# Seeding the two store-completion semaphores and rebasing every wait on them

A Trainium2 kernel in raw Bass, reviewed for correctness before it was run.

## The reference

~~~python
import numpy as np
import jax
import jax.numpy as jnp
def _softmax(x, axis=-1):
    return jax.nn.softmax(x, axis=axis)
def _gelu(x):
    return jax.nn.gelu(x, approximate=True)
def _silu(x):
    return jax.nn.silu(x)
def _sigmoid(x):
    return jax.nn.sigmoid(x)
def _layernorm(x, axis=-1, eps=1e-05):
    m = jnp.mean(x, axis=axis, keepdims=True)
    v = jnp.var(x, axis=axis, keepdims=True)
    return (x - m) / jnp.sqrt(v + eps)
def _scatter_add(tgt, idx, src, axis=0):
    return tgt.at[idx].add(src)
def _segment_sum(src, seg, n):
    return jax.ops.segment_sum(src, seg, n)
kernel_name = 'mk_adj_resnorm_d2_adj_r2_bc7989'
def setup_inputs(seed: int=0):
    np.random.seed(seed)
    _w = jnp.asarray
    def _rec_inputs():
        import jax
        import jax.numpy as jnp
        _gk = jax.random.key(seed)
        x = -0.0005207 + 1.001 * jax.random.normal(jax.random.fold_in(_gk, 1), (8, 1024, 128), jnp.float32)
        _a = jax.random.bernoulli(jax.random.fold_in(_gk, 2), 0.00195312, (1024, 1024))
        _a = jnp.logical_or(_a, jnp.swapaxes(_a, -1, -2))
        _a = jnp.logical_or(_a, jnp.eye(1024, dtype=bool))
        adj = _a.astype(jnp.int32)
        return (x, adj)
    x, adj = _rec_inputs()
    def _L0_gnn_setup():
        import jax, jax.numpy as jnp
        import numpy as np
        import math
        CHUNK = 128
        NUM_HEADS = 4
        EPS = 1e-05
        key = jax.random.key(seed)
        ks = jax.random.split(key, 12)
        B, N, F = (4, 1024, 128)
        x = jax.random.normal(ks[0], (B, N, F), dtype=jnp.float32)
        adj_matrix = jax.random.randint(ks[1], (N, N), 0, 2, dtype=jnp.int32)
        s = 1.0 / math.sqrt(F)
        Wq = jax.random.normal(ks[2], (F, F), dtype=jnp.float32) * s
        bq = jnp.zeros((F,), dtype=jnp.float32)
        Wk = jax.random.normal(ks[3], (F, F), dtype=jnp.float32) * s
        bk = jnp.zeros((F,), dtype=jnp.float32)
        Wv = jax.random.normal(ks[4], (F, F), dtype=jnp.float32) * s
        bv = jnp.zeros((F,), dtype=jnp.float32)
        Wo = jax.random.normal(ks[5], (F, F), dtype=jnp.float32) * s
        bo = jnp.zeros((F,), dtype=jnp.float32)
        gamma = jnp.ones((F,), dtype=jnp.float32)
        beta = jnp.zeros((F,), dtype=jnp.float32)
        return {'x': x, 'adj_matrix': adj_matrix, 'Wq': Wq, 'bq': bq, 'Wk': Wk, 'bk': bk, 'Wv': Wv, 'bv': bv, 'Wo': Wo, 'bo': bo, 'gamma': gamma, 'beta': beta}
    _L0_gnn_all = _L0_gnn_setup()
    _L0_gnn_in = {k: v for k, v in _L0_gnn_all.items() if k in ('Wq', 'bq', 'Wk', 'bk', 'Wv', 'bv', 'Wo', 'bo', 'gamma', 'beta')}
    del _L0_gnn_all
    def _L1_gnn_setup():
        import jax, jax.numpy as jnp
        import numpy as np
        B, N, D_IN, D_OUT, H = (64, 256, 128, 128, 4)
        HD = D_OUT // H
        key = jax.random.key(seed)
        ks = jax.random.split(key, 10)
        x = jax.random.normal(ks[0], (B, N, D_IN), dtype=jnp.float32)
        adj = jax.random.randint(ks[1], (N, N), 0, 2, dtype=jnp.int32)
        adj = adj.at[jnp.arange(N), jnp.arange(N)].set(1)
        s_in = 1.0 / np.sqrt(D_IN)
        s_out = 1.0 / np.sqrt(D_OUT)
        wq = jax.random.uniform(ks[2], (D_OUT, D_IN), jnp.float32, -s_in, s_in)
        bq = jax.random.uniform(ks[3], (D_OUT,), jnp.float32, -s_in, s_in)
        wk = jax.random.uniform(ks[4], (D_OUT, D_IN), jnp.float32, -s_in, s_in)
        bk = jax.random.uniform(ks[5], (D_OUT,), jnp.float32, -s_in, s_in)
        wv = jax.random.uniform(ks[6], (D_OUT, D_IN), jnp.float32, -s_in, s_in)
        bv = jax.random.uniform(ks[7], (D_OUT,), jnp.float32, -s_in, s_in)
        wo = jax.random.uniform(ks[8], (D_OUT, D_OUT), jnp.float32, -s_out, s_out)
        bo = jax.random.uniform(ks[9], (D_OUT,), jnp.float32, -s_out, s_out)
        return {'x': x, 'adj': adj, 'wq': wq, 'bq': bq, 'wk': wk, 'bk': bk, 'wv': wv, 'bv': bv, 'wo': wo, 'bo': bo}
    _L1_gnn_all = _L1_gnn_setup()
    _L1_gnn_in = {k: v for k, v in _L1_gnn_all.items() if k in ('wq', 'bq', 'wk', 'bk', 'wv', 'bv', 'wo', 'bo')}
    del _L1_gnn_all
    return {'x': x, 'adj': adj, 'L0_gnn_Wq': _L0_gnn_in['Wq'], 'L0_gnn_bq': _L0_gnn_in['bq'], 'L0_gnn_Wk': _L0_gnn_in['Wk'], 'L0_gnn_bk': _L0_gnn_in['bk'], 'L0_gnn_Wv': _L0_gnn_in['Wv'], 'L0_gnn_bv': _L0_gnn_in['bv'], 'L0_gnn_Wo': _L0_gnn_in['Wo'], 'L0_gnn_bo': _L0_gnn_in['bo'], 'L0_gnn_gamma': _L0_gnn_in['gamma'], 'L0_gnn_beta': _L0_gnn_in['beta'], 'L1_gnn_wq': _L1_gnn_in['wq'], 'L1_gnn_bq': _L1_gnn_in['bq'], 'L1_gnn_wk': _L1_gnn_in['wk'], 'L1_gnn_bk': _L1_gnn_in['bk'], 'L1_gnn_wv': _L1_gnn_in['wv'], 'L1_gnn_bv': _L1_gnn_in['bv'], 'L1_gnn_wo': _L1_gnn_in['wo'], 'L1_gnn_bo': _L1_gnn_in['bo']}
def reference(x, adj, L0_gnn_Wq, L0_gnn_bq, L0_gnn_Wk, L0_gnn_bk, L0_gnn_Wv, L0_gnn_bv, L0_gnn_Wo, L0_gnn_bo, L0_gnn_gamma, L0_gnn_beta, L1_gnn_wq, L1_gnn_bq, L1_gnn_wk, L1_gnn_bk, L1_gnn_wv, L1_gnn_bv, L1_gnn_wo, L1_gnn_bo):
    import jax
    import jax.numpy as jnp
    def _L0_gnn_ref(x, adj_matrix, Wq, bq, Wk, bk, Wv, bv, Wo, bo, gamma, beta):
        import jax, jax.numpy as jnp
        import numpy as np
        import math
        CHUNK = 128
        NUM_HEADS = 4
        EPS = 1e-05
        B, N, Fin = x.shape
        H = NUM_HEADS
        Dout = Wq.shape[0]
        Dh = Dout // H
        Nc = N // CHUNK
        q = (x @ Wq.T + bq).reshape(B, N, H, Dh).transpose(0, 2, 1, 3)
        k = (x @ Wk.T + bk).reshape(B, N, H, Dh).transpose(0, 2, 1, 3)
        v = (x @ Wv.T + bv).reshape(B, N, H, Dh).transpose(0, 2, 1, 3)
        kc = k.reshape(B, H, Nc, CHUNK, Dh)
        vc = v.reshape(B, H, Nc, CHUNK, Dh)
        scores = jnp.einsum('bhnd,bhjcd->bhnjc', q, kc) / jnp.sqrt(jnp.asarray(Dh, dtype=q.dtype))
        scores = jnp.clip(scores, -10.0, 10.0)
        mask = adj_matrix.reshape(N, Nc, CHUNK)[None, None]
        scores = jnp.where(mask == 0, jnp.asarray(-10.0, scores.dtype), scores)
        attn = jax.nn.softmax(scores, axis=-1)
        ctx = jnp.einsum('bhnjc,bhjcd->bhnd', attn, vc)
        ctx = ctx.transpose(0, 2, 1, 3).reshape(B, N, Dout)
        out = ctx @ Wo.T + bo
        out = out + x
        mu = jnp.mean(out, axis=-1, keepdims=True)
        var = jnp.mean(jnp.square(out - mu), axis=-1, keepdims=True)
        out = (out - mu) * jax.lax.rsqrt(var + EPS) * gamma + beta
        return out
    def _L1_gnn_ref(x, adj, wq, bq, wk, bk, wv, bv, wo, bo):
        import jax, jax.numpy as jnp
        import numpy as np
        B, N, D_IN, D_OUT, H = (64, 256, 128, 128, 4)
        HD = D_OUT // H
        b, n, _ = x.shape
        q = (x @ wq.T + bq).reshape(b, n, H, HD).transpose(0, 2, 1, 3)
        k = (x @ wk.T + bk).reshape(b, n, H, HD).transpose(0, 2, 1, 3)
        v = (x @ wv.T + bv).reshape(b, n, H, HD).transpose(0, 2, 1, 3)
        scores = jnp.einsum('bhnd,bhmd->bhnm', q, k) / jnp.sqrt(jnp.float32(HD))
        scores = jnp.where(adj[None, None] == 0, -jnp.inf, scores)
        attn = jnp.nan_to_num(jax.nn.softmax(scores, axis=-1), nan=0.0)
        out = jnp.einsum('bhnm,bhmd->bhnd', attn, v)
        out = out.transpose(0, 2, 1, 3).reshape(b, n, D_OUT)
        return out @ wo.T + bo
    x = _layernorm(x + _L0_gnn_ref(x, adj, L0_gnn_Wq, L0_gnn_bq, L0_gnn_Wk, L0_gnn_bk, L0_gnn_Wv, L0_gnn_bv, L0_gnn_Wo, L0_gnn_bo, L0_gnn_gamma, L0_gnn_beta), axis=-1)
    x = _layernorm(x + _L1_gnn_ref(x, adj, L1_gnn_wq, L1_gnn_bq, L1_gnn_wk, L1_gnn_bk, L1_gnn_wv, L1_gnn_bv, L1_gnn_wo, L1_gnn_bo), axis=-1)
    return x
_drawn_inputs = setup_inputs
def setup_inputs(seed=0):
    import zlib
    import numpy as np
    out = dict(_drawn_inputs(seed))
    spreads = {'L0_gnn_bq': (0.0, 0.8),
     'L0_gnn_bk': (0.0, 2.0),
     'L0_gnn_bv': (0.0, 0.1),
     'L0_gnn_bo': (0.0, 0.294),
     'L0_gnn_gamma': (1.0, 0.2),
     'L0_gnn_beta': (0.0, 0.1)}
    factors = {'L1_gnn_bq': 8.0, 'L1_gnn_bk': 64.0}
    for name, (base, spread) in spreads.items():
        noise = np.random.default_rng([zlib.crc32(name.encode()), seed]).standard_normal(out[name].shape)
        drawn = base * np.exp(spread * noise) if base else spread * noise
        out[name] = jnp.asarray(drawn.astype(out[name].dtype))
    for name, factor in factors.items():
        out[name] = (out[name] * factor).astype(out[name].dtype)
    return out
~~~

## The kernel before

This version passed the check below.

~~~python
from collections import namedtuple
from contextlib import ExitStack
import concourse.bass as bass
from concourse import mybir
F32 = mybir.dt.float32
F32R = mybir.dt.float32r
BF16 = mybir.dt.bfloat16
I8 = mybir.dt.int8
I32 = mybir.dt.int32
ALU = mybir.AluOpType
ACT = mybir.ActivationFunctionType
AX_X = mybir.AxisListType.X
P = 128
HEADS = 4
HD = P // HEADS
RING = 8
STAGE = 4
CLIP = 10.0
MASKED = -1e30
EPS = 1e-5
UNITS = 32
PAIRS = 16
SETUP_USES = 4
DMA = 16
STACK_DMAS = 16
Batch = namedtuple("Batch", "layer par g b turn first at")
def uses_of(batch, prev, nxt):
    order = []
    if prev is not None:
        order += (["R1"] if prev.layer else []) + ["Wo1"]
    if nxt is not None:
        order += ["X0", "X1", "Q0", "Q1", "K0", "K1", "V0"]
    if batch is not None and batch.layer:
        order += ["R0"]
    if nxt is not None:
        order += ["V1"]
    if batch is not None:
        order += ["Wo0"]
    return order
def wait(eng, sem, n):
    if isinstance(n, int) and n <= 0:
        return
    eng.wait_ge(sem, n)
def wait_alone(eng, sem, n, passed):
    wait(eng, sem, n)
    if not isinstance(n, int):
        eng.sem_inc(passed, 1)
def adj_block_kernel(
    nc, x, adj, wq0, bq0, wk0, bk0, wv0, bv0, wo0, bo0, gamma, beta,
    wq1, bq1, wk1, bk1, wv1, bv1, wo1, bo1, out, x1_dram,
):
    B, N, F = x.shape
    T = N // P
    assert F == P and T == 8 and B == 8
    SCALE = float(HD) ** -0.5
    HALF = N // 2
    x_view = x.rearrange("b (t p) f -> b p t f", p=P)
    x1_view = x1_dram.rearrange("b (t p) f -> b p t f", p=P)
    out_view = out.rearrange("b (t p) f -> b p t f", p=P)
    def one(view, b):
        return view[bass.ds(b, 1)].rearrange("o p t f -> (o p) t f")
    with ExitStack() as ctx:
        def sb(name, shape, dt=F32):
            return ctx.enter_context(nc.sbuf_tensor(name, shape, dt))
        def sem(name):
            return ctx.enter_context(nc.semaphore(name))
        clip_mask = sb("clip_mask", [P, T, N], I8)
        bias_mask = sb("bias_mask", [P, T, N], BF16)
        has_edge = sb("has_edge", [P, T])
        q_stack = [sb(f"q_stack{i}", [P, HEADS, N], F32R) for i in range(2)]
        k_stack = [sb(f"k_stack{i}", [P, HEADS, N], F32R) for i in range(2)]
        v_tok = [sb(f"v_tok{i}", [P, T, P]) for i in range(2)]
        stage = sb("stage", [P, STAGE, N])
        ring = sb("ring", [P, RING, N])
        x_in = sb("x_in", [P, T, P])
        x_t = sb("x_t", [P, N])
        hi = {"Q": sb("q_hi", [P, N], F32R), "K": sb("k_hi", [P, N], F32R)}
        lo = {"Q": sb("q_lo", [P, N], F32R), "K": sb("k_lo", [P, N], F32R)}
        x_res = sb("x_res", [P, T, P])
        x_bo = sb("x_bo", [P, T, P])
        y = [sb(f"y{i}", [P, T, P]) for i in range(2)]
        b_rows = y[1][0:1, :, :].rearrange("p t f -> p (t f)")
        norm_row = sb("norm_row", [P, 2, HALF])
        scaled = sb("scaled", [P, 2, HALF])
        ctx_t = sb("ctx_t", [P, 2, HALF])
        w_t = sb("w_t", [P, 2, 4, P])
        b_cols = sb("b_cols", [P, 4])
        b_all = sb("b_all", [P, 6, P])
        ident = sb("ident", [P, P])
        ident_bf = sb("ident_bf", [P, P], BF16)
        ones = sb("ones", [P, P])
        row_max = sb("row_max", [P, 2, UNITS])
        row_sum = sb("row_sum", [P, 2, UNITS])
        inv_sum = sb("inv_sum", [P, 16])
        stats = sb("stats", [P, T, 6])
        moments = sb("moments", [P, T, 2])
        rstd = sb("rstd", [P, T])
        power = sb("power", [P, T])
        score = ctx.enter_context(nc.psum_tensor("score", [P, 2, N], F32))
        acc = ctx.enter_context(nc.psum_tensor("acc", [P, 3, HALF], F32))
        work = ctx.enter_context(nc.psum_tensor("work", [P, HALF], F32))
        consts_made = sem("consts_made")
        weights_loaded = sem("weights_loaded")
        adj_loaded = sem("adj_loaded")
        setup_done = sem("setup_done")
        mask_biased = sem("mask_biased")
        mask_turned = sem("mask_turned")
        mask_clipped = sem("mask_clipped")
        xin_loaded = sem("xin_loaded")
        xres_loaded = sem("xres_loaded")
        q_stacked = sem("q_stacked")
        k_stacked = sem("k_stacked")
        stored = [sem(f"stored{i}") for i in range(2)]
        work_ready = sem("work_ready")
        work_read = sem("work_read")
        hi_ready = sem("hi_ready")
        xbo_ready = sem("xbo_ready")
        l0_scores = sem("l0_scores")
        l0_clipped = sem("l0_clipped")
        l0_exped = sem("l0_exped")
        l0_sums = sem("l0_sums")
        l0_ctx = sem("l0_ctx")
        l0_lned = sem("l0_lned")
        l0_inv = sem("l0_inv")
        l0_scaled = sem("l0_scaled")
        l0_summed = sem("l0_summed")
        l1_scores = sem("l1_scores")
        l1_masked = sem("l1_masked")
        l1_exped = sem("l1_exped")
        l1_turned = sem("l1_turned")
        l1_copied0 = sem("l1_copied0")
        l1_copied1 = sem("l1_copied1")
        l1_ctx = sem("l1_ctx")
        l1_recip = sem("l1_recip")
        l1_inv = sem("l1_inv")
        l1_expanded = sem("l1_expanded")
        l1_normed = sem("l1_normed")
        stats_made = sem("stats_made")
        moments_made = sem("moments_made")
        ln_steps = sem("ln_steps")
        waits_passed = {e: sem(f"waits_passed_{e}") for e in ("sp", "dve", "pool")}
        def ln_base(m):
            return 11 * m.b if m.layer == 0 else 11 * B + 4 * m.b
        def moments_base(m):
            return 2 * m.b if m.layer == 0 else 2 * B + m.b
        def use(m, prev, nxt, name):
            return m.at + uses_of(m, prev, nxt).index(name) + 1
        def on_dve(u):
            return u % 4 == 1
        def walk(eng, body, prologue, epilogue):
            at0 = SETUP_USES + 8
            def batch(layer, par, b, turn):
                if layer == 0:
                    at = at0 if isinstance(b, int) and b == 0 else at0 - 1 + 10 * b
                else:
                    at = at0 - 1 + 10 * B if isinstance(b, int) and b == 0 else at0 - 2 + 10 * B + 12 * b
                return Batch(layer, par, b + B * layer, b, turn, isinstance(b, int) and b == 0, at)
            prologue(batch(0, 0, 0, 0))
            for layer in range(2):
                before = batch(0, 1, B - 1, B // 2 - 1) if layer else None
                body(batch(layer, 0, 0, 0), before, batch(layer, 1, 1, 0))
                with eng.Fori(0, (B - 2) // 2) as i:
                    odd, even = batch(layer, 1, 2 * i + 1, i), batch(layer, 0, 2 * i + 2, i + 1)
                    body(odd, batch(layer, 0, 2 * i, i), even)
                    body(even, odd, batch(layer, 1, 2 * i + 3, i + 1))
                last = batch(layer, 1, B - 1, B // 2 - 1)
                body(last, batch(layer, 0, B - 2, B // 2 - 1), batch(1, 0, 0, 0) if layer == 0 else None)
            epilogue(last)
        def last_at():
            return SETUP_USES + 8 - 2 + 10 * B + 12 * (B - 1) + 4
        TAIL = range(UNITS, UNITS + 7)
        def at_once(m):
            return m.layer == 1 and m.first
        block = ctx.enter_context(nc.Block())
        @block.sync
        def _(sp):
            w_in = x_t[:, :].rearrange("p (l m f) -> p l m f", l=2, m=4)
            for i, w in enumerate((wq0, wk0, wv0, wo0, wq1, wk1, wv1, wo1)):
                sp.dma_start(w_in[:, i // 4, i % 4, :], w).then_inc(weights_loaded, DMA)
            for i, v in enumerate((bq0, bk0, bq1, bk1)):
                sp.dma_start(b_cols[:, i:i + 1], v.rearrange("(d a) -> d a", a=1)).then_inc(weights_loaded, DMA)
            for i, v in enumerate((bo0, bo1, bv0, bv1, gamma, beta)):
                sp.dma_start(b_rows[0:1, i * P:(i + 1) * P], v.rearrange("(a d) -> a d", a=1)).then_inc(weights_loaded, DMA)
            adj_view = adj.rearrange("(t p) k -> p t k", p=P)
            adj_in = ring[:, :, :].bitcast(I32)
            sp.dma_start(x_in[:, :, :], x_view[0]).then_inc(xin_loaded, DMA)
            for t in range(T):
                sp.dma_start(adj_in[:, t, :], adj_view[:, t, :]).then_inc(adj_loaded, DMA)
            def stack(m, which, base, first_use):
                dst = (q_stack if which == "Q" else k_stack)[m.par]
                done = q_stacked if which == "Q" else k_stacked
                slots = (hi, hi, lo, lo) if which == "Q" else (hi, lo, hi, lo)
                wait_alone(sp, work_read, first_use + 1, waits_passed["sp"])
                if m.layer == 0:
                    wait_alone(sp, l0_scores, UNITS * (m.b - 1), waits_passed["sp"])
                else:
                    wait_alone(sp, l0_scores, UNITS * B - UNITS * (1 if m.first else 0), waits_passed["sp"])
                    wait_alone(sp, l1_scores, UNITS * (m.b - 1), waits_passed["sp"])
                for j, part in enumerate(slots):
                    for h in range(HEADS):
                        sp.dma_start(dst[HD * j:HD * j + HD, h, :].bitcast(F32),
                                     part[which][HD * h:HD * h + HD, :].bitcast(F32)).then_inc(done, DMA)
            def load_residual(m, prev):
                if m.layer == 1:
                    wait_alone(sp, stored[m.par], DMA * (m.turn + 1), waits_passed["sp"])
                source = x_view if m.layer == 0 else x1_view
                if prev is not None:
                    wait_alone(sp, xbo_ready, m.g, waits_passed["sp"])
                    if prev.layer == 0:
                        wait_alone(sp, ln_steps, ln_base(prev) + 7, waits_passed["sp"])
                sp.dma_start(x_res[:, :, :], one(source, m.b) if not m.first else source[0]).then_inc(xres_loaded, DMA)
            def store(m):
                target = x1_view if m.layer == 0 else out_view
                wait_alone(sp, ln_steps, ln_base(m) + (11 if m.layer == 0 else 4), waits_passed["sp"])
                sp.dma_start(one(target, m.b), y[m.par][:, :, :]).then_inc(stored[m.par], DMA)
            def body(m, prev, nxt):
                if nxt is not None:
                    wait_alone(sp, hi_ready, 4 * m.g + 4, waits_passed["sp"])
                    if nxt.layer == 1:
                        wait_alone(sp, stored[nxt.par], DMA * (nxt.turn + 1), waits_passed["sp"])
                    source = x_view if nxt.layer == 0 else x1_view
                    sp.dma_start(x_in[:, :, :], one(source, nxt.b)).then_inc(xin_loaded, DMA)
                    stack(nxt, "Q", m, use(m, prev, nxt, "Q0"))
                    stack(nxt, "K", m, use(m, prev, nxt, "K0"))
                load_residual(m, prev)
                if prev is not None:
                    store(prev)
            def prologue(m):
                stack(m, "Q", m, SETUP_USES + 3)
                stack(m, "K", m, SETUP_USES + 5)
            def epilogue(m):
                store(m)
                for half in stored:
                    sp.wait_ge(half, DMA * B)
            walk(sp, body, prologue, epilogue)
        @block.tensor
        def _(pe):
            def fill(n, at=None):
                wait(pe, work_read, n - 1)
            pe.wait_ge(consts_made, 5)
            pe.wait_ge(weights_loaded, DMA * 18)
            for layer in range(2):
                fill(layer + 1)
                for m in range(4):
                    mm = pe.transpose(work[:, m * P:(m + 1) * P],
                                      x_t[:, (layer * 4 + m) * P:(layer * 4 + m + 1) * P], ident[:, :])
                mm.then_inc(work_ready, 1)
            for i, (a, b) in enumerate(((0, 4), (4, 6))):
                fill(3 + i)
                pe.matmul(work[:, 0:(b - a) * P], ones[0:1, :], b_rows[0:1, a * P:b * P],
                          start=True, stop=True).then_inc(work_ready, 1)
            def prep(m, name, n):
                half = int(name[1])
                cols = slice(half * HALF, (half + 1) * HALF)
                fill(n)
                if name[0] == "X":
                    if half == 0:
                        pe.wait_ge(xin_loaded, DMA * (m.g + 1))
                    for t in range(4):
                        mm = pe.transpose(work[:, t * P:(t + 1) * P], x_in[:, 4 * half + t, :], ident[:, :])
                elif name[0] == "V":
                    for t in range(4):
                        mm = pe.matmul(work[:, t * P:(t + 1) * P], x_t[:, (4 * half + t) * P:(4 * half + t + 1) * P],
                                       w_t[:, m.layer, 2, :], start=True, stop=True)
                else:
                    mm = pe.matmul(work[:, :], w_t[:, m.layer, "QK".index(name[0]), :], x_t[:, cols],
                                   start=True, stop=True)
                mm.then_inc(work_ready, 1)
            def project(m, half, n):
                fill(n)
                if m.layer == 0:
                    pe.wait_ge(l0_summed, 14 * m.b + 7 * (half + 1))
                else:
                    pe.wait_ge(l1_normed, 2 * m.b + half + 1)
                for t in range(4):
                    mm = pe.matmul(work[:, t * P:(t + 1) * P], ctx_t[:, half, t * P:(t + 1) * P],
                                   w_t[:, m.layer, 3, :], start=True, stop=True)
                mm.then_inc(work_ready, 1)
            def turn_inverse(m, half, n):
                fill(n)
                pe.wait_ge(l1_expanded, 2 * m.b + half + 1)
                for t in range(4):
                    mm = pe.transpose(work[:, t * P:(t + 1) * P], norm_row[:, 0, t * P:(t + 1) * P], ident[:, :])
                mm.then_inc(work_ready, 1)
            def scores(m, u):
                if u == 0:
                    pe.wait_ge(q_stacked, DMA * STACK_DMAS * (m.g + 1))
                    pe.wait_ge(k_stacked, DMA * STACK_DMAS * (m.g + 1))
                    if m.layer == 0 and m.first:
                        pe.wait_ge(mask_clipped, T)
                    if m.layer == 1 and m.first:
                        pe.wait_ge(l0_clipped, UNITS * B)
                qs, ks = q_stack[m.par], k_stack[m.par]
                if m.layer == 0:
                    wait(pe, l0_clipped, UNITS * m.b + u - 1)
                    half, kt, hp = u // 16, u // 2 % 8, u % 2
                    for i in range(2):
                        h = 2 * hp + i
                        mm = pe.matmul(score[:, u % 2, i * HALF:(i + 1) * HALF], ks[:, h, kt * P:(kt + 1) * P],
                                       qs[:, h, half * HALF:(half + 1) * HALF], start=True, stop=True)
                    mm.then_inc(l0_scores, 1)
                else:
                    wait(pe, l1_masked, UNITS * m.b + u - 1)
                    qt, h = u // 4, u % 4
                    for i in range(2):
                        mm = pe.matmul(score[:, u % 2, i * HALF:(i + 1) * HALF], qs[:, h, qt * P:(qt + 1) * P],
                                       ks[:, h, i * HALF:(i + 1) * HALF], start=True, stop=True)
                    mm.then_inc(l1_scores, 1)
            def pair(m, p):
                pe.wait_ge(l0_exped, UNITS * m.b + 2 * p + 2)
                if p == 0:
                    wait(pe, l0_scaled, PAIRS * m.b)
                    wait(pe, l0_inv, PAIRS * m.b)
                else:
                    wait(pe, l0_scaled, PAIRS * m.b + p - 1)
                for what in range(2):
                    if what and p:
                        pe.wait_ge(l0_lned, PAIRS * m.b + p)
                    bank = (2 * p + what) % 3
                    for h in range(HEADS):
                        u = 2 * p + h // 2
                        w = v_tok[m.par][:, p % 8, HD * h:HD * h + HD] if what else ones[:, 0:HD]
                        mm = pe.matmul(acc[HD * h:HD * h + HD, bank, :], w,
                                       ring[:, u % RING, (h % 2) * HALF:(h % 2 + 1) * HALF],
                                       start=True, stop=True)
                    mm.then_inc(l0_ctx if what else l0_sums, 1)
            def turn(m, u):
                pe.wait_ge(l1_exped, UNITS * m.b + u + 1)
                if m.first and u == 0:
                    pe.wait_ge(l0_lned, PAIRS * B)
                    pe.wait_ge(l0_scaled, PAIRS * B)
                for c in range(2):
                    wait(pe, (l1_copied0, l1_copied1)[c], UNITS * m.b + u)
                    for t in range(4):
                        mm = pe.transpose(acc[:, c, t * P:(t + 1) * P],
                                          stage[:, u % STAGE, (4 * c + t) * P:(4 * c + t + 1) * P], ident[:, :])
                    mm.then_inc(l1_turned, 1)
            def context(m, qt):
                pe.wait_ge(l1_copied0, UNITS * m.b + 4 * qt + 4)
                pe.wait_ge(l1_copied1, UNITS * m.b + 4 * qt + 4)
                if qt % 4 == 0:
                    wait(pe, l1_normed, 2 * m.b + qt // 4)
                for kt in range(T):
                    for h in range(HEADS):
                        mm = pe.matmul(acc[HD * h:HD * h + HD, 2, (qt % 4) * P:(qt % 4 + 1) * P],
                                       v_tok[m.par][:, kt, HD * h:HD * h + HD],
                                       ring[:, (4 * qt + h) % RING, kt * P:(kt + 1) * P],
                                       start=(kt == 0), stop=(kt == T - 1))
                mm.then_inc(l1_ctx, 1)
            def attend(m, s):
                if m.layer == 0:
                    if s % 2 and 5 <= s <= 35:
                        pair(m, (s - 5) // 2)
                else:
                    if 3 <= s < UNITS + 3:
                        turn(m, s - 3)
                    if s % 4 == 0 and 8 <= s <= 36:
                        context(m, (s - 8) // 4)
            PREP_AT = {10: "X0", 11: "X1", 12: "Q0", 14: "Q1", 16: "K0", 18: "K1", 20: "V0", 22: "V1"}
            def body(m, prev, nxt):
                if at_once(m):
                    for s in TAIL:
                        attend(prev, s)
                for s in range(UNITS):
                    scores(m, s)
                    if prev is not None:
                        if not at_once(m):
                            attend(prev, s + UNITS)
                        if prev.layer and s == 5:
                            turn_inverse(prev, 1, use(m, prev, nxt, "R1"))
                        if s == 8:
                            project(prev, 1, use(m, prev, nxt, "Wo1"))
                    attend(m, s)
                    if nxt is not None and s in PREP_AT:
                        prep(nxt, PREP_AT[s], use(m, prev, nxt, PREP_AT[s]))
                    if m.layer and s == 21:
                        turn_inverse(m, 0, use(m, prev, nxt, "R0"))
                    if s == 27:
                        project(m, 0, use(m, prev, nxt, "Wo0"))
            def prologue(m):
                for i, name in enumerate(("X0", "X1", "Q0", "Q1", "K0", "K1", "V0", "V1")):
                    prep(m, name, SETUP_USES + 1 + i)
                score_bf = score[:, :, :].bitcast(BF16).rearrange("p a (c n) -> p (a c) n", c=2)
                pe.wait_ge(mask_biased, T)
                for kt in range(T):
                    wait(pe, mask_clipped, kt - 3)
                    for qt in range(T):
                        mm = pe.transpose(score_bf[:, kt % 4, qt * P:(qt + 1) * P],
                                          bias_mask[:, qt, kt * P:(kt + 1) * P], ident_bf[:, :])
                    mm.then_inc(mask_turned, 1)
            def epilogue(m):
                for s in range(UNITS, UNITS + 5):
                    attend(m, s)
                turn_inverse(m, 1, last_at() + 1)
                project(m, 1, last_at() + 2)
            walk(pe, body, prologue, epilogue)
        @block.vector
        def _(dve):
            for layer in range(2):
                dve.wait_ge(work_ready, layer + 1)
                dve.tensor_scalar(w_t[:, layer, 0, :], work[:, 0:P], SCALE, None, ALU.mult)
                dve.tensor_copy(w_t[:, layer, 1:4, :],
                                work[:, P:4 * P].rearrange("p (m f) -> p m f", m=3)).then_inc(work_read, 1)
            for i, (a, b) in enumerate(((0, 4), (4, 6))):
                dve.wait_ge(work_ready, 3 + i)
                dve.tensor_copy(b_all[:, a:b, :], work[:, 0:(b - a) * P].rearrange("p (m f) -> p m f", f=P))\
                   .then_inc(work_read, 1)
            dve.tensor_scalar(b_cols[:, 0:4:2], b_cols[:, 0:4:2], SCALE, None, ALU.mult).then_inc(setup_done, 1)
            adj_in = ring[:, :, :].bitcast(I32)
            score_bf = score[:, :, :].bitcast(BF16).rearrange("p a (c n) -> p (a c) n", c=2)
            def clip_masks():
                for t in range(T):
                    if t == 0:
                        dve.wait_ge(adj_loaded, DMA * T)
                    dve.tensor_scalar(bias_mask[:, t, :], adj_in[:, t, :], 0.0, MASKED, ALU.is_equal, ALU.mult)\
                       .then_inc(mask_biased, 1)
                dve.wait_ge(mask_biased, T)
                dve.tensor_reduce(has_edge[:, :], bias_mask[:, :, :], AX_X, ALU.max).then_inc(setup_done, 1)
                dve.wait_ge(setup_done, 2)
                dve.tensor_scalar(has_edge[:, :], has_edge[:, :], 0.0, None, ALU.is_equal).then_inc(setup_done, 1)
                for kt in range(T):
                    dve.wait_ge(mask_turned, kt + 1)
                    dve.tensor_scalar(clip_mask[:, kt, :], score_bf[:, kt % 4, :], -2 * CLIP, CLIP,
                                      ALU.max, ALU.add).then_inc(mask_clipped, 1)
            def low_part(m, name, n):
                which, half = name[0], int(name[1])
                cols = slice(half * HALF, (half + 1) * HALF)
                k = ("Q0", "Q1", "K0", "K1").index(name)
                dve.wait_ge(hi_ready, 4 * m.g + k + 1)
                c = 2 * m.layer + "QK".index(which)
                dve.scalar_tensor_tensor(out=lo[which][:, cols], in0=work[:, :], scalar=b_cols[:, c:c + 1],
                                         in1=hi[which][:, cols].bitcast(F32), op0=ALU.add, op1=ALU.subtract)\
                   .then_inc(work_read, 1)
            def take_v(m, half, n):
                dve.wait_ge(work_ready, n)
                if m.layer == 0:
                    wait(dve, l0_ctx, PAIRS * (m.b - 1))
                else:
                    dve.wait_ge(l0_ctx, PAIRS * B - PAIRS * (1 if m.first else 0))
                    wait(dve, l1_ctx, T * (m.b - 1))
                dve.tensor_tensor(v_tok[m.par][:, 4 * half:4 * half + 4, :],
                                  work[:, :].rearrange("p (t f) -> p t f", t=4),
                                  b_all[:, 2 + m.layer, :][:, None, :].to_broadcast([P, 4, P]), ALU.add)\
                   .then_inc(work_read, 1)
            def clip(m, u):
                dve.wait_ge(l0_scores, UNITS * m.b + u + 1)
                wait(dve, l0_exped, UNITS * m.b + u - STAGE + 1)
                half, kt = u // 16, u // 2 % 8
                dve.scalar_tensor_tensor(
                    out=stage[:, u % STAGE, :].rearrange("p (h n) -> p h n", h=2),
                    in0=score[:, u % 2, :].rearrange("p (h n) -> p h n", h=2), scalar=-CLIP,
                    in1=clip_mask[:, kt, half * HALF:(half + 1) * HALF][:, None, :].to_broadcast([P, 2, HALF]),
                    op0=ALU.max, op1=ALU.min).then_inc(l0_clipped, 1)
            def scale_pair(m, p):
                dve.wait_ge(l0_ctx, PAIRS * m.b + p + 1)
                dve.wait_ge(l0_inv, PAIRS * m.b + p + 1)
                half, kt = p // 8, p % 8
                if kt == 0:
                    target = ctx_t[:, half, :]
                else:
                    target = scaled[:, p % 2, :]
                    adds = 7 * half + kt - 1
                    wait(dve, l0_summed, 14 * m.b + adds - (1 if kt > 1 else 0))
                dve.tensor_tensor(target, acc[:, (2 * p + 1) % 3, :], norm_row[:, p % 2, :], ALU.mult)\
                   .then_inc(l0_scaled, 1)
            def mask_max(m, u):
                dve.wait_ge(l1_scores, UNITS * m.b + u + 1)
                wait_alone(dve, l1_turned, 2 * (UNITS * m.b + u - STAGE + 1), waits_passed["dve"])
                if m.first and u == 0:
                    dve.wait_ge(l0_exped, UNITS * B)
                dve.tensor_tensor_reduce(
                    out=stage[:, u % STAGE, :], in0=score[:, u % 2, :], in1=bias_mask[:, u // 4, :],
                    scale=-1.0, scalar=3e38, op0=ALU.add, op1=ALU.min,
                    accum_out=row_max[:, m.par, u:u + 1]).then_inc(l1_masked, 1)
            def copy_turned(m, u):
                dve.wait_ge(l1_turned, 2 * (UNITS * m.b + u + 1))
                wait(dve, l1_ctx, T * m.b + u // 4 - 1)
                dve.tensor_copy(ring[:, u % RING, HALF:N], acc[:, 1, :]).then_inc(l1_copied1, 1)
            def invert(m, half):
                dve.wait_ge(l1_exped, UNITS * m.b + 16 * (half + 1))
                wait(dve, l1_expanded, 2 * m.b + half)
                dve.reciprocal(inv_sum[:, :], row_sum[:, m.par, 16 * half:16 * half + 16]).then_inc(l1_recip, 1)
            def normalise(m, half, n):
                dve.wait_ge(l1_ctx, T * m.b + 4 * (half + 1))
                dve.wait_ge(work_read, n)
                dve.tensor_tensor(ctx_t[:, half, :], acc[:, 2, :], norm_row[:, 1, :], ALU.mult).then_inc(l1_normed, 1)
            def add_residual(m, half, n):
                dve.wait_ge(work_ready, n)
                if half == 0:
                    dve.wait_ge(xbo_ready, m.g + 1)
                    wait(dve, stored[m.par], DMA * (m.turn + B // 2 * m.layer))
                dve.tensor_tensor(y[m.par][:, 4 * half:4 * half + 4, :],
                                  work[:, :].rearrange("p (t f) -> p t f", t=4),
                                  x_bo[:, 4 * half:4 * half + 4, :], ALU.add).then_inc(work_read, 1)
            def layer_stats(m, which, n):
                if which == 0:
                    dve.wait_ge(work_read, n)
                    wait(dve, ln_steps, ln_base(m))
                else:
                    dve.wait_ge(ln_steps, ln_base(m) + 7)
                base = moments_base(m) + which
                for t in range(T):
                    dve.bn_stats(stats[:, t, :], y[m.par][:, t, :]).then_inc(stats_made, 1)
                wait_alone(dve, stats_made, T * (base + 1), waits_passed["dve"])
                for t in range(T):
                    mm = dve.bn_aggr(moments[:, t, :], stats[:, t, :])
                mm.then_inc(moments_made, 1)
            def attend(m, s, n_r=(None, None)):
                if m.layer == 0:
                    if s % 2 and 7 <= s <= 37:
                        scale_pair(m, (s - 7) // 2)
                else:
                    if 4 <= s < UNITS + 4 and on_dve(s - 4):
                        copy_turned(m, s - 4)
            LOW_AT = {13: "Q0", 15: "Q1", 17: "K0", 19: "K1"}
            V_AT = {21: 0, 23: 1}
            def body(m, prev, nxt):
                if at_once(m):
                    for s in TAIL:
                        attend(prev, s)
                for s in range(UNITS):
                    (mask_max if m.layer else clip)(m, s)
                    if prev is not None:
                        if not at_once(m):
                            attend(prev, s + UNITS)
                        if prev.layer and s == 2:
                            invert(prev, 1)
                        if prev.layer and s == 6:
                            normalise(prev, 1, use(m, prev, nxt, "R1"))
                        if s == 9:
                            n = use(m, prev, nxt, "Wo1")
                            add_residual(prev, 1, n)
                            layer_stats(prev, 0, n)
                        if prev.layer == 0 and s == 22:
                            layer_stats(prev, 1, None)
                    attend(m, s)
                    if nxt is not None:
                        if s in LOW_AT:
                            low_part(nxt, LOW_AT[s], use(m, prev, nxt, LOW_AT[s]))
                        if s in V_AT:
                            take_v(nxt, V_AT[s], use(m, prev, nxt, f"V{V_AT[s]}"))
                    if m.layer and s == 17:
                        invert(m, 0)
                    if m.layer and s == 22:
                        normalise(m, 0, use(m, prev, nxt, "R0"))
                    if s == 28:
                        add_residual(m, 0, use(m, prev, nxt, "Wo0"))
            def prologue(m):
                for i, name in enumerate(("Q0", "Q1", "K0", "K1")):
                    low_part(m, name, SETUP_USES + 3 + i)
                for half in range(2):
                    take_v(m, half, SETUP_USES + 7 + half)
                clip_masks()
            def epilogue(m):
                for s in range(UNITS, UNITS + 5):
                    attend(m, s)
                invert(m, 1)
                normalise(m, 1, last_at() + 1)
                add_residual(m, 1, last_at() + 2)
                layer_stats(m, 0, last_at() + 2)
            walk(dve, body, prologue, epilogue)
        @block.scalar
        def _(act):
            def take_x(half, n):
                act.wait_ge(work_ready, n)
                act.activation(x_t[:, half * HALF:(half + 1) * HALF], work[:, :], ACT.Copy).then_inc(work_read, 1)
            def high_part(m, name, n):
                which, half = name[0], int(name[1])
                act.wait_ge(work_ready, n)
                wait(act, q_stacked if which == "Q" else k_stacked, DMA * STACK_DMAS * m.g)
                c = 2 * m.layer + "QK".index(which)
                act.activation(hi[which][:, half * HALF:(half + 1) * HALF], work[:, :], ACT.Identity,
                               bias=b_cols[:, c:c + 1]).then_inc(hi_ready, 1)
            def exp0(m, u):
                act.wait_ge(l0_clipped, UNITS * m.b + u + 1)
                wait(act, l0_ctx, PAIRS * m.b + u // 2 - 3)
                act.activation(ring[:, u % RING, :], stage[:, u % STAGE, :], ACT.Exp).then_inc(l0_exped, 1)
            def log_sums(m, p):
                act.wait_ge(l0_sums, PAIRS * m.b + p + 1)
                wait(act, l0_scaled, PAIRS * m.b + p - 1)
                act.activation(norm_row[:, p % 2, :], acc[:, (2 * p) % 3, :], ACT.Ln).then_inc(l0_lned, 1)
            def inverse_sums(m, p):
                act.wait_ge(l0_lned, PAIRS * m.b + p + 1)
                act.activation(norm_row[:, p % 2, :], norm_row[:, p % 2, :], ACT.Exp, scale=-1.0).then_inc(l0_inv, 1)
            def exp1(m, u):
                act.wait_ge(l1_masked, UNITS * m.b + u + 1)
                act.activation(stage[:, u % STAGE, :], stage[:, u % STAGE, :], ACT.Exp,
                               bias=row_max[:, m.par, u:u + 1], scale=-1.0,
                               accum_out=row_sum[:, m.par, u:u + 1]).then_inc(l1_exped, 1)
            def copy_turned(m, u, c):
                act.wait_ge(l1_turned, 2 * (UNITS * m.b + u) + c + 1)
                wait(act, l1_ctx, T * m.b + u // 4 - 1)
                act.activation(ring[:, u % RING, c * HALF:(c + 1) * HALF], acc[:, c, :], ACT.Copy)\
                   .then_inc((l1_copied0, l1_copied1)[c], 1)
            def take_inverse(m, half, n):
                act.wait_ge(work_ready, n)
                wait(act, l1_normed, 2 * m.b + half)
                act.activation(norm_row[:, 1, :], work[:, :], ACT.Copy).then_inc(work_read, 1)
            def attend(m, s):
                if m.layer == 1 and 4 <= s < UNITS + 4:
                    copy_turned(m, s - 4, 0)
                    if not on_dve(s - 4):
                        copy_turned(m, s - 4, 1)
            def pair_before(m, s):
                if m is not None and m.layer == 0 and s % 2 == 0 and 6 <= s <= 36:
                    log_sums(m, (s - 6) // 2)
            def pair_after(m, s):
                if m is not None and m.layer == 0 and s % 2 == 0 and 6 <= s <= 36:
                    inverse_sums(m, (s - 6) // 2)
            def body(m, prev, nxt):
                if at_once(m):
                    for s in TAIL:
                        pair_before(prev, s)
                        pair_after(prev, s)
                for s in range(UNITS):
                    if not at_once(m):
                        pair_before(prev, s + UNITS)
                    pair_before(m, s)
                    (exp1 if m.layer else exp0)(m, s)
                    if not at_once(m):
                        pair_after(prev, s + UNITS)
                    pair_after(m, s)
                    if prev is not None:
                        if not at_once(m):
                            attend(prev, s + UNITS)
                        if prev.layer and s == 5:
                            take_inverse(prev, 1, use(m, prev, nxt, "R1"))
                    attend(m, s)
                    if nxt is not None:
                        if s in (10, 11):
                            take_x(s - 10, use(m, prev, nxt, f"X{s - 10}"))
                        if s in (12, 14, 16, 18):
                            name = {12: "Q0", 14: "Q1", 16: "K0", 18: "K1"}[s]
                            high_part(nxt, name, use(m, prev, nxt, name))
                    if m.layer and s == 21:
                        take_inverse(m, 0, use(m, prev, nxt, "R0"))
            def prologue(m):
                act.wait_ge(setup_done, 1)
                for half in range(2):
                    take_x(half, SETUP_USES + 1 + half)
                for i, name in enumerate(("Q0", "Q1", "K0", "K1")):
                    high_part(m, name, SETUP_USES + 3 + i)
                act.wait_ge(mask_biased, T)
            def epilogue(m):
                for s in range(UNITS, UNITS + 5):
                    attend(m, s)
                take_inverse(m, 1, last_at() + 1)
            walk(act, body, prologue, epilogue)
        @block.gpsimd
        def _(pool):
            pool.memset(ident[:, :], 0.0).then_inc(consts_made, 1)
            pool.memset(ones[:, :], 1.0).then_inc(consts_made, 1)
            pool.memset(power[:, :], -0.5).then_inc(consts_made, 1)
            pool.wait_ge(consts_made, 3)
            pool.affine_select(out=ident[:, :], in_=ident[:, :], compare_op=ALU.not_equal, fill=1.0, base=0,
                               pattern=[[-1, P]], channel_multiplier=1).then_inc(consts_made, 1)
            pool.wait_ge(consts_made, 4)
            pool.tensor_copy(ident_bf[:, :], ident[:, :]).then_inc(consts_made, 1)
            def spread(row):
                return row[:, None, :].to_broadcast([P, T, P])
            def per_token(col):
                return col[:, :, None].to_broadcast([P, T, P])
            def add_bias(m, prev, n_free):
                pool.wait_ge(xres_loaded, DMA * (m.g + 1))
                if prev is not None:
                    pool.wait_ge(work_read, n_free)
                else:
                    pool.wait_ge(work_read, 3)
                pool.tensor_tensor(x_bo[:, :, :], x_res[:, :, :], spread(b_all[:, m.layer, :]), ALU.add)\
                    .then_inc(xbo_ready, 1)
            def step(op, m, k):
                if k > 1:
                    wait_alone(pool, ln_steps, ln_base(m) + k - 1, waits_passed["pool"])
                op().then_inc(ln_steps, 1)
            def norm(m, k0, which):
                wait_alone(pool, moments_made, moments_base(m) + which + 1, waits_passed["pool"])
                yt = y[m.par][:, :, :]
                step(lambda: pool.tensor_scalar(rstd[:, :], moments[:, :, 1], EPS, 1.0, ALU.add, ALU.mult), m, k0)
                step(lambda: pool.tensor_tensor(rstd[:, :], rstd[:, :], power[:, :], ALU.pow), m, k0 + 1)
                step(lambda: pool.tensor_tensor(yt, yt, per_token(moments[:, :, 0]), ALU.subtract), m, k0 + 2)
                step(lambda: pool.tensor_tensor(yt, yt, per_token(rstd[:, :]), ALU.mult), m, k0 + 3)
            def affine_residual(m):
                yt = y[m.par][:, :, :]
                step(lambda: pool.tensor_tensor(yt, yt, spread(b_all[:, 4, :]), ALU.mult), m, 5)
                step(lambda: pool.tensor_tensor(yt, yt, spread(b_all[:, 5, :]), ALU.add), m, 6)
                step(lambda: pool.tensor_tensor(yt, yt, x_res[:, :, :], ALU.add), m, 7)
            def sum_pair(m, p):
                half, kt = p // 8, p % 8
                pool.wait_ge(l0_scaled, PAIRS * m.b + p + 1)
                if kt:
                    wait(pool, l0_summed, 14 * m.b + 7 * half + kt - 1)
                    pool.tensor_tensor(ctx_t[:, half, :], ctx_t[:, half, :], scaled[:, p % 2, :], ALU.add)\
                        .then_inc(l0_summed, 1)
            def expand(m, half, n_free):
                pool.wait_ge(l1_recip, 2 * m.b + half + 1)
                if m.first and half == 0:
                    pool.wait_ge(l0_scaled, PAIRS * B)
                elif n_free is not None:
                    pool.wait_ge(work_ready, n_free)
                for t in range(4):
                    mm = pool.tensor_tensor(
                        norm_row[:, 0, t * P:(t + 1) * P].rearrange("p (h d) -> p h d", h=HEADS),
                        inv_sum[:, 4 * t:4 * t + 4][:, :, None].to_broadcast([P, HEADS, HD]),
                        has_edge[:, 4 * half + t:4 * half + t + 1][:, :, None].to_broadcast([P, HEADS, HD]),
                        ALU.mult)
                mm.then_inc(l1_expanded, 1)
            def attend(m, s):
                if m.layer == 0 and s % 2 == 0 and 8 <= s <= 38:
                    sum_pair(m, (s - 8) // 2)
            def body(m, prev, nxt):
                if at_once(m):
                    for s in TAIL:
                        attend(prev, s)
                for s in range(UNITS):
                    if prev is not None:
                        if not at_once(m):
                            attend(prev, s + UNITS)
                        if prev.layer and s == 3:
                            expand(prev, 1, prev.at + uses_of(prev, prev, m).index("R0") + 1 - (1 if prev.first else 0))
                    attend(m, s)
                    if prev is not None:
                        if s == 11:
                            norm(prev, 1, 0)
                        if s == 15 and prev.layer == 0:
                            affine_residual(prev)
                        if s == 23 and prev.layer == 0:
                            norm(prev, 8, 1)
                    if m.layer and s == 18:
                        expand(m, 0, use(m, prev, nxt, "R1") if prev.layer else None)
                    if s == 20:
                        add_bias(m, prev, use(m, prev, nxt, "Wo1") if prev is not None else None)
            def prologue(m):
                pass
            def epilogue(m):
                expand(m, 1, m.at + 3)
                norm(m, 1, 0)
            walk(pool, body, prologue, epilogue)
_INS = ["x", "adj"] + [f"L0_gnn_{n}" for n in ("Wq", "bq", "Wk", "bk", "Wv", "bv", "Wo", "bo", "gamma", "beta")] \
    + [f"L1_gnn_{n}" for n in ("wq", "bq", "wk", "bk", "wv", "bv", "wo", "bo")]
def kernel(**inputs):
    import numpy as _np
    import concourse.bacc as _bacc
    from concourse import mybir as _mybir
    from concourse.bass_utils import run_bass_kernel_spmd as _run
    nc = _bacc.Bacc("TRN2", target_bir_lowering=False, num_devices=1)
    arrays, args = {}, []
    for name in _INS:
        a = _np.ascontiguousarray(inputs[name])
        arrays[f"in_{name}"] = a
        args.append(nc.dram_tensor(f"in_{name}", a.shape, _mybir.dt.from_np(a.dtype), kind="ExternalInput").ap())
    shape = tuple(inputs["x"].shape)
    out = nc.dram_tensor("out_0", shape, _mybir.dt.float32, kind="ExternalOutput").ap()
    x1 = nc.dram_tensor("x1_scratch", shape, _mybir.dt.float32, kind="Internal").ap()
    adj_block_kernel(nc, *args, out, x1)
    r = _run(nc, [arrays], core_ids=[0])
    return r.results[0]["out_0"]
~~~

## The change

The two `stored` semaphores count finished output DMAs for the even and the odd `y` buffer. The change starts each at one DMA's worth, 16, by an increment at the head of the sync engine's stream, and raises every wait on them by the same 16. Each `y` buffer then begins with a credit that says it is free. The first use in `add_residual` waits on a positive count like every later use, including the first loop trip, where the register-held value used to be zero.

~~~diff
--- before.py
+++ after.py
@@ -173,8 +173,10 @@
             return m.layer == 1 and m.first
         block = ctx.enter_context(nc.Block())
         @block.sync
         def _(sp):
+            for half in stored:
+                sp.sem_inc(half, DMA)
             w_in = x_t[:, :].rearrange("p (l m f) -> p l m f", l=2, m=4)
             for i, w in enumerate((wq0, wk0, wv0, wo0, wq1, wk1, wv1, wo1)):
                 sp.dma_start(w_in[:, i // 4, i % 4, :], w).then_inc(weights_loaded, DMA)
             for i, v in enumerate((bq0, bk0, bq1, bk1)):
@@ -201,9 +203,9 @@
                         sp.dma_start(dst[HD * j:HD * j + HD, h, :].bitcast(F32),
                                      part[which][HD * h:HD * h + HD, :].bitcast(F32)).then_inc(done, DMA)
             def load_residual(m, prev):
                 if m.layer == 1:
-                    wait_alone(sp, stored[m.par], DMA * (m.turn + 1), waits_passed["sp"])
+                    wait_alone(sp, stored[m.par], DMA * (m.turn + 2), waits_passed["sp"])
                 source = x_view if m.layer == 0 else x1_view
                 if prev is not None:
                     wait_alone(sp, xbo_ready, m.g, waits_passed["sp"])
                     if prev.layer == 0:
@@ -216,9 +218,9 @@
             def body(m, prev, nxt):
                 if nxt is not None:
                     wait_alone(sp, hi_ready, 4 * m.g + 4, waits_passed["sp"])
                     if nxt.layer == 1:
-                        wait_alone(sp, stored[nxt.par], DMA * (nxt.turn + 1), waits_passed["sp"])
+                        wait_alone(sp, stored[nxt.par], DMA * (nxt.turn + 2), waits_passed["sp"])
                     source = x_view if nxt.layer == 0 else x1_view
                     sp.dma_start(x_in[:, :, :], one(source, nxt.b)).then_inc(xin_loaded, DMA)
                     stack(nxt, "Q", m, use(m, prev, nxt, "Q0"))
                     stack(nxt, "K", m, use(m, prev, nxt, "K0"))
@@ -230,9 +232,9 @@
                 stack(m, "K", m, SETUP_USES + 5)
             def epilogue(m):
                 store(m)
                 for half in stored:
-                    sp.wait_ge(half, DMA * B)
+                    sp.wait_ge(half, DMA * (B + 1))
             walk(sp, body, prologue, epilogue)
         @block.tensor
         def _(pe):
             def fill(n, at=None):
@@ -487,9 +489,9 @@
             def add_residual(m, half, n):
                 dve.wait_ge(work_ready, n)
                 if half == 0:
                     dve.wait_ge(xbo_ready, m.g + 1)
-                    wait(dve, stored[m.par], DMA * (m.turn + B // 2 * m.layer))
+                    wait(dve, stored[m.par], DMA * (m.turn + B // 2 * m.layer + 1))
                 dve.tensor_tensor(y[m.par][:, 4 * half:4 * half + 4, :],
                                   work[:, :].rearrange("p (t f) -> p t f", t=4),
                                   x_bo[:, 4 * half:4 * half + 4, :], ALU.add).then_inc(work_read, 1)
             def layer_stats(m, which, n):
~~~

## The check

The check is the build for the chip, then a run in the instruction-level simulator with its race detector on. The run must end, and the outputs must be finite and agree with the reference within bounds. The ways it can end:

A. it passes
B. a data race: two accesses to the same memory (SBUF, PSUM or DRAM) that nothing orders, a PSUM bank conflict among them
C. a semaphore race: a wait that different increments can meet, or an increment or clear that is not ordered with a wait and can change what the wait sees
D. deadlock or hang: instructions wait on each other for ever, whether the build finds the cycle, the simulator stops, or the run times out
E. NaN or inf turns up in an output or on the way
F. wrong values: finite, but they differ from the reference by more than the check allows
G. a read of memory that was never written or still holds another tile's data, or an access out of bounds
H. the build refuses the kernel: no space, an operand or instruction that the hardware rules do not allow, or a check of the builder such as low-precision accumulation
I. the chip stops the program with an error

## The review, before the run

**Coverage of the rebase.** `stored` is touched in six places besides its allocation.
- The seed is `sp.sem_inc(half, DMA)`.
- The only DMA increment is in `store`.
- The waits are in `load_residual`, sync `body`, sync `epilogue` and `add_residual` on the vector engine.
- All four waits moved by exactly one unit, and no other engine reads the semaphore.

**Totals.** Every sync `body` with a predecessor stores it, and `epilogue` stores the last batch. That gives 16 stores, 8 per parity. Each semaphore ends at 16 + 8·16 = 144, which is `DMA * (B + 1)`. Nothing is left short, so the final wait ends and still covers the last store.

**Reuse of `y`, layer 0.** `add_residual` waits for `DMA * (turn + 1)`.
- Batch 0 waits for 16, met by the seed alone. Formerly this wait was skipped as a constant zero.
- Batch 1 runs in trip i=0 and also waits for 16. Formerly this was a register wait of zero.
- Batch 2 waits for 32, the seed plus batch 0's store.
- Batch 7 has turn 3 and waits for 64, the seed plus stores 1, 3 and 5.

**Reuse of `y`, layer 1.** The value is `DMA * (turn + 5)`. Batch 0 waits for 80, the seed plus four layer-0 stores. Batch 7 waits for 128, the seed plus seven stores. Each wait needs exactly the earlier stores of its parity, as before.

**DRAM write then read of `x1_dram`.** The loads wait for `DMA * (turn + 2)`. Layer-1 batch 0 needs 32, so layer-0 batch 0 has landed. Layer-1 batch 7 needs 80, so all four odd layer-0 stores have landed. The store of layer-0 batch 7 is issued in the first layer-1 body, well before that load. No new cycle appears.

**Can another increment meet a wait?** The seed comes first in sync program order. The first store of each parity is also ordered behind it by a chain:
- seed;
- vector wait for 16;
- write of `y`;
- statistics, then `ln_steps`;
- sync wait on `ln_steps`;
- store.

A DMA therefore cannot supply the 16 that the first wait wants. Later stores of one parity are ordered the same way, because each buffer is rewritten only after the previous store's full 16. Two DMAs never fill one count together.

**Deadlock at the start.** The seed waits for nothing and precedes the weight loads, so the vector engine cannot be stranded on its new first wait.

**Register expressions and wait placement.** `turn` is an integer outside the loops and `i` or `i + 1` inside. Adding one more constant is the same arithmetic as the existing `DMA * (nxt.turn + 1)`. The sync load waits keep `wait_alone`. The vector engine's three consecutive waits in `add_residual` already occurred as constants in layer 1 and as register values in the loops.

**Untouched.** PSUM banks, `work` use numbers, stacks, masks, dtypes and numerics are identical. No new memory access is made and no data ordering is weakened.

**Least trust: `sp.sem_inc(half, DMA)` itself.** It puts an engine increment of 16 on a semaphore that DMAs also raise. Elsewhere `sem_inc` is used only with 1, on semaphores no DMA touches. The Trainium skill's DMA: Bandwidth & Descriptors page advises a dedicated semaphore that is zero at its first DMA use; here it is 16. If the builder or simulator enforced that, this would be a refusal or a semaphore complaint. The value stays a multiple of 16, though, and the increment is ordered before every DMA that follows. The same page says a sequencer itself adds any completion excess over 16, so adding more than one is within its ability. `work_read` already mixes increments from two engines and passes.

Chances: A 74%, B 1%, C 9%, D 3%, E 0.5%, F 1%, G 0.5%, H 9%, I 2%.

Forecast: A.

## The result

The version passed the check.

## Which parts matter

Each of these was run through the same check:

- the change without its part at lines 205 to 205 (from `wait_alone(sp, stored[m.par], DMA * (m.turn + 1), waits_passed["sp"])`) of the kernel before: passed the check
- the change without its part at lines 220 to 220 (from `wait_alone(sp, stored[nxt.par], DMA * (nxt.turn + 1), waits_passed["sp`) of the kernel before: passed the check
- the change without its part at lines 234 to 234 (from `sp.wait_ge(half, DMA * B)`) of the kernel before: failed with a semaphore race ("SemaphoreRace: The program ends on core 0 but no engine of the core is ordered after these semaphore increments. Wait for each on core 0 before the program ends (a plain Pool drain also waits for Pool's own DMAs): /   semaphore $111 stored0: SP (I-599) (incremented it to 144) /   semaphore $112 stored1: SP (I-601) (incremented it to 144)")

## Why

**What must hold.** Each `stored` semaphore now counts one seed of 16 plus eight stores, four per layer, and so ends at 144. Every wait on it keeps its meaning only if it rises by the same 16.

**Program end.** `sp.wait_ge(half, DMA * (B + 1))` asks for 144, the seed plus all eight stores. The run with the old `DMA * B` kept shows the cost of a slip here. A count of 128 is met by the seed and seven stores, so the eighth is not awaited. The check reported "SemaphoreRace: The program ends on core 0 but no engine of the core is ordered after these semaphore increments", and named `stored0` and `stored1`, each "incremented it to 144". This part is needed.

**The seed against the first waits.** `sp.sem_inc(half, DMA)` stands at the head of the sync stream and waits for nothing. On the vector engine, batch 0's `add_residual` at s = 28 of its own body now waits for 16, and only the seed can supply it. In code order, the store of batch 0 comes in the sync body of batch 1. That store waits on `ln_steps`, which follows the statistics the vector engine makes after that `add_residual`. Dropping the seed alone would therefore leave the vector engine and the sync engine waiting for each other (not run). The same chain puts each parity's first store after the seed, so the two increments cannot meet one wait in either order.

**Reuse of `y`.** The wait in `add_residual` is `DMA * (m.turn + B // 2 * m.layer + 1)`. Layer-0 batch 2 asks for 32, the seed plus the store of batch 0. Layer-1 batch 7 asks for 128, the seed plus seven stores. Without the `+ 1`, batch 2 would ask for 16, which the seed alone meets, so this wait would no longer cover batch 0's store. This was not run.

**The residual load, line 205.** The run that kept the old `DMA * (m.turn + 1)` passed. In the preceding body the sync engine had already waited, for the same batch, at line 220 with `DMA * (nxt.turn + 2)`. Every layer-1 batch is some body's `nxt`, including batch 0 in the last layer-0 body. The later wait is thus covered in the same engine's program order.

**The early load, line 220.** The run that kept the old count here also passed. With the seed, the old count is one store short. Count batches globally, 0 to 15, so that layer-1 batch b is 8 + b.
- Before this load the sync engine waits on `hi_ready` for batch 7 + b. Those high parts are made in the body of batch 6 + b.
- There the scalar engine has passed an `exp` that waited on the vector engine in that same body.
- The vector engine had by then passed `add_residual` of batch 4 + b, in an earlier body.
- That wait needs every earlier store of the parity, among them that of batch b, which is the `x1_dram` block being loaded. For b = 0 it asks for 48, the seed plus the stores of batches 0 and 2.

So another chain orders the DRAM write before this read for all eight batches. The chain is counted from the code; the run shows only that no race was found.

**Not settled.** No run left out the seed or the `add_residual` part, and none kept both old load waits together. Since the kernel before passed without any seed, the runs do not show that the credit was needed.

## On a chip

The DMA page's rules for kernel authors ask that a DMA semaphore be 0 at its first DMA use, while `stored` holds 16 there. The simulator pass does not show how a chip treats that, and nothing shown tests it.

## The review in hindsight

The forecast was right. The deciding step was the totals line, "Each semaphore ends at 16 + 8·16 = 144, which is `DMA * (B + 1)`", joined with the chain from the seed to the first store. The run that kept the old final wait confirmed the figure: the tool names 144 on both semaphores.

The review also put its least trust in a sensible place, `sp.sem_inc(half, DMA)`, and the check accepted an increment of 16 on a semaphore that DMAs also raise.

One gap remains. Under the `x1_dram` heading it counted the stores behind the load waits but did not ask what else orders those loads. Line 205 follows line 220 on the same engine for the same batch, and line 220 is itself covered through `hi_ready` and `add_residual`. Both were readable in the code, and they show that only some of the rebased waits carry weight by themselves.

## What to carry to other kernels

When a semaphore is given a starting credit, list every wait on it and recompute each count as seed plus the exact completions it stands for. A wait left at its old count still ends, one completion too early, so what it can lose is ordering; here the final wait left one short failed as a semaphore race, while each load wait left one short passed. For each wait, also ask whether an earlier wait on the same engine or another chain already covers it: a pass with that wait weakened does not prove the smaller count right in itself. Check that the first DMA on the semaphore is ordered after the seed, and weigh that a credit on a DMA semaphore departs from the DMA page's rule that it be 0 at its first DMA use, which a simulator pass does not settle.
